# A change to a kernel

A Trainium2 kernel in raw Bass. Each change is traced through the code before it is run; then its result is given, and at the end why.

## The inputs

From the reference program:

~~~python
kernel_name = 'mk_prb_d2_jaxref_r8_e3fe69'
~~~

The reference program's inputs, by name, type and shape:

~~~text
L0_attn_x: float32 [8, 512, 128]
L0_attn_Wqkv: float32 [384, 128]
L0_attn_bqkv: float32 [384]
L0_attn_gq: float32 [128]
L0_attn_gk: float32 [128]
L0_attn_Wout: float32 [128, 128]
L0_attn_bout: float32 [128]
L0_attn_gout: float32 [128]
L0_ffn_weight: float32 [128, 128]
L0_ffn_bias: float32 [128]
L1_attn_key: float32 [256, 2, 128]
L1_attn_value: float32 [256, 2, 128]
L1_attn_mag_q: float32 []
L1_attn_dir_q: float32 [128, 128]
L1_attn_A_q: float32 [8, 128]
L1_attn_B_q: float32 [128, 8]
L1_attn_bias_q: float32 [128]
L1_attn_mag_v: float32 []
L1_attn_dir_v: float32 [128, 128]
L1_attn_A_v: float32 [8, 128]
L1_attn_B_v: float32 [128, 8]
L1_attn_bias_v: float32 [128]
L1_attn_k_w: float32 [128, 128]
L1_attn_k_b: float32 [128]
L1_attn_out_w: float32 [128, 128]
L1_attn_out_b: float32 [128]
L1_ffn_w_gate: float32 [16, 128]
L1_ffn_w1_e: float32 [16, 64, 128]
L1_ffn_w3_e: float32 [16, 64, 128]
L1_ffn_w2_e: float32 [16, 128, 64]
L1_ffn_w1_s: float32 [128, 128]
L1_ffn_w3_s: float32 [128, 128]
L1_ffn_w2_s: float32 [128, 128]
~~~

## The kernel

This version passes the check below. Parts that the changes do not touch are left out, as marked.

~~~python
from contextlib import ExitStack
import numpy as np
import concourse.bass as bass
from concourse import mybir
ALU = mybir.AluOpType
ACT = mybir.ActivationFunctionType
AX_X = mybir.AxisListType.X
F32 = mybir.dt.float32
F32R = mybir.dt.float32r
I32 = mybir.dt.int32
P = 128
NB, L, D = 8, 512, 128
NJ = L // P
NT = NB * NJ
H, HD = 16, 8
MXB = 32
NBLK = D // MXB
FP6_MAX = 7.5
FP6_MAGIC = 1.5 * 2.0 ** 20
NE, EF = 16, 64
NG, EG = 4, NE // 4
TOPG, TOPK = 2, 4
NH = NT // 2
NPAIR = 6
NS = NE * EF // P + 1
FW = NS * P
QKV = 3 * D
QKVG = QKV + NE
RANK = 8
LN_EPS = 1e-5
RMS_EPS = 1.1920929e-07
DEN_EPS = 1e-6
ROUTE_EPS = 1e-6
SCALE = HD ** -0.5
NSLOT = 2 * NJ
TH = NB // 2
NBIAS = QKV + 2 * D + QKVG
NROOT = 5 * NJ
EXP_BITS = 0x7F800000
MARK = -2.0
def build(nc, d, out):
    with ExitStack() as ctx:
        def sb(name, shape, dt=F32):
            return ctx.enter_context(nc.sbuf_tensor(name, shape, dt))
        early = ctx.enter_context(ExitStack())
        def sba(name, shape, dt=F32):
            return early.enter_context(nc.sbuf_tensor(name, shape, dt))
        def bank(name):
            return ctx.enter_context(nc.psum_tensor(name, [P, 512], F32))
        def sem(name):
            return ctx.enter_context(nc.semaphore(name))
        def bc(ap, axis, n):
            ap = ap.unsqueeze(axis)
            shape = list(ap.shape)
            shape[axis] = n
            return ap.to_broadcast(shape)
        def f32(ap):
            return ap.bitcast(F32)
        def after(eng, s, n):
            if isinstance(n, int) and n <= 0:
                return
            eng.wait_ge(s, n)
        x = sb("x", [P, NB, NJ, D])
        ident = sb("ident", [P, P])
# ... lines 65 to 137 left out
        T0, T1, Q0, Q1, VK, ND0, ND1, Q2 = (
            bank(n) for n in ("T0", "T1", "Q0", "Q1", "VK", "ND0", "ND1", "Q2"))
        QB = (Q0, Q1)
        def tiles(b):
            return b[:, :].rearrange("p (j f) -> p j f", j=NJ)
        ld_x = [sem(f"ld_x{n}") for n in range(3)]
# ... lines 144 to 183 left out
        LNV, RSQ = 4, 5
# ... lines 185 to 221 left out
        l1_kept = sem("l1_kept")
        early.close()
        routing = ctx.enter_context(ExitStack())
        def sbr(name, shape, dt=F32):
            return routing.enter_context(nc.sbuf_tensor(name, shape, dt))
        sc = sbr("sc", [P, NT, NE])
        pairs = sbr("pairs", [P, NH * NG, NPAIR])
        gs = sbr("gs", [P, NH * NG])
        cmp_gt = sbr("cmp_gt", [P, NH, NG, NG])
        cmp_eq = sbr("cmp_eq", [P, NH, NG, NG])
        rank = sbr("rank", [P, NH * NG])
        allowed = sbr("allowed", [P, NH * NG])
        minus1 = sbr("minus1", [P, NH * NG])
        sa = sbr("sa", [P, NH, NE])
        masked = sbr("masked", [P, NH, NE])
        top = sbr("top", [P, NH, 8])
        chosen = sbr("chosen", [P, NH, NE])
        wsel = sbr("wsel", [P, NH, NE])
        wsum = sbr("wsum", [P, 3, NH])
        comb2 = sbr("comb2", [P, NT, 2 * NE])
        routing.close()
        prod_pv = sb("prod_pv", [P, 2, NB, D])
        psum_p = sb("psum_p", [P, 2, TH, H])
        att = sb("att", [P, TH, D])
        attT = sb("attT", [P, TH, P])
        yT = sb("yT", [P, TH, P])
        fin = sb("fin", [P, 2, TH, D])
        sg = sb("sg", [P, 2, 512])
        sgc = sb("sgc", [P, 2, 512])
        hid = sb("hid", [P, 3, 512])
        sel = sb("sel", [P, NJ, NS - 1, P], F32R)
        combT = sb("combT", [P, NB, P], F32R)
        prod_qk = sb("prod_qk", [P, 2, NB, D])
        scr = sb("scr", [P, 2, TH, NB, H])
        smax = sb("smax", [P, TH, H])
        prob = sb("prob", [P, TH, NB, H])
        r_sig = sem("r_sig")
        r_step = sem("r_step")
        comb2_ready = sem("comb2_ready")
        combT_ps = sem("combT_ps")
        combT_ready = sem("combT_ready")
        sel_zeroed = sem("sel_zeroed")
        g_ps = sem("g_ps")
        u_ps = sem("u_ps")
        c_ps = sem("c_ps")
        sg_ready = sem("sg_ready")
        sgc_ready = sem("sgc_ready")
        hid_ready = sem("hid_ready")
        y_ps = sem("y_ps")
        yT_ready = sem("yT_ready")
        qk_prod = sem("qk_prod")
        qk_red = sem("qk_red")
        s_max = sem("s_max")
        s_sub = sem("s_sub")
        p_ready = sem("p_ready")
        pv_prod = sem("pv_prod")
        pv_red = sem("pv_red")
        p_sum = sem("p_sum")
        att_ready = sem("att_ready")
        attT_ps = sem("attT_ps")
        attT_ready = sem("attT_ready")
        yback_ps = sem("yback_ps")
        fin_ready = sem("fin_ready")
        fin_free = sem("fin_free")
        xTs_free = sem("xTs_free")
        stored = sem("stored")
        STEPS = NB + 4
        DEPTH = 5
        def chunk(i, k):
            c = i - k
            return c if not isinstance(i, int) or 0 <= c < NB else None
        def run(i, k, part):
            c = chunk(i, k)
            if c is not None:
                part(c)
        LAST_L1 = NB - 3
        def run_next(i, k, part):
            c = chunk(i, k)
            if c is not None and not (isinstance(c, int) and c >= LAST_L1):
                part(c)
        def run_end(i, k, part):
            c = chunk(i, k)
            if isinstance(c, int) and c >= LAST_L1:
                part(c)
        def l1_bank(c, j):
            if isinstance(c, int) and c >= LAST_L1:
                return (Q2, Q0, Q1)[(NJ * (c - LAST_L1) + j) % 3]
            return Q2
        def pipeline(eng, step, last_step=None):
            for i in range(STEPS - 1):
                step(i)
            (last_step or step)(STEPS - 1)
        def at(i, n):
            return isinstance(i, int) and i == n
        def after_first(i):
            return not isinstance(i, int) or i > 0
        def before_last(i):
            return not isinstance(i, int) or i < STEPS - 1
        def upto(c):
            return min(c, NB) if isinstance(c, int) else c
        def slots(eng, slot):
            for n in range(NSLOT):
                slot(n, n // 2, n % 2)
        COMB_SLICE = 3
        def comb_bank(h):
            return (T0, Q2)[h]
        def side(half, s):
            return (half + s) % 2
        def follow(n, j, half):
            if isinstance(n, int) and n == NSLOT - 1:
                return None
            return (j, 1) if half == 0 else (j + 1, 0)
        def blocks(t):
            return t[:, :, :].rearrange("p j (g f) -> p (j g) f", f=MXB)
        def settle(eng):
            eng.sem_inc(waited[eng.engine], 1)
        block = ctx.enter_context(nc.Block())
        @block.sync
        def _(sp):
            xv = d["x"].rearrange("b (j p) f -> p b j f", p=P)
            sp.dma_start(x[:, 0], xv[:, 0]).then_inc(ld_x[0], 16)
            sp.dma_start(wqkv_raw[:, :], d["wqkvT"]).then_inc(ld_w0, 16)
            sp.dma_start(rope_c[:, :, 0, :], d["c_cos"]).then_inc(ld_rope, 16)
            sp.dma_start(x[:, 1], xv[:, 1]).then_inc(ld_x[1], 16)
            sp.wait_ge(ld_w0, 48)
            sp.dma_start(x[:, 2:NB], xv[:, 2:NB]).then_inc(ld_x[2], 16)
            sp.dma_start(wraw[:, 0:FW - P], d["w1T"]).then_inc(ld_w1, 16)
            sp.dma_start(wraw[:, FW - P:FW], d["w1sT"]).then_inc(ld_w1, 16)
            sp.dma_start(w2[:, 0:NS - 1, :], d["w2T"].rearrange("(s p) h -> p s h", p=P)).then_inc(ld_w2, 16)
            sp.dma_start(w2[:, NS - 1, :], d["w2sT"]).then_inc(ld_w2, 16)
            sp.dma_start(wout2[:, :], d["wout2T"]).then_inc(ld_w2, 16)
            sp.dma_start(bout2[:, :], d["bout2"].rearrange("(p a) -> p a", a=1)).then_inc(ld_w2, 16)
            sp.dma_start(tri[:, :, :], d["c_tri"]).then_inc(ld_tri, 16)
            sp.sem_inc(xTs_free, 1)
            sp.sem_inc(fin_free, 2)
            for b in range(NB):
                sp.wait_ge(xn2T_hi, b + 1)
                settle(sp)
                sp.dma_start(f32(xT_hi[:, b]), f32(xTs_hi[:, :, :])).then_inc(xT_kept, 16)
                sp.wait_ge(xn2T_lo, b + 1)
                settle(sp)
                sp.dma_start(f32(xT_lo[:, b]), f32(xTs_lo[:, :, :])).then_inc(xT_kept, 16)
                sp.wait_ge(xT_kept, 32 * b + 32)
                sp.sem_inc(xTs_free, 1)
            ov = out.rearrange("b (j p) f -> p b j f", p=P)
            def slot(n, j, half):
                sp.wait_ge(fin_ready, n + 1)
                settle(sp)
                sp.dma_start(ov[:, TH * half:TH * half + TH, j, :], fin[:, half]).then_inc(stored, 16)
                sp.wait_ge(stored, 16 * n + 16)
                sp.sem_inc(fin_free, 1)
            slots(sp, slot)
        def exp_of(act):
            def run(n, half):
                act.wait_ge(s_sub, n + 1)
                after(act, pv_prod, TH * n)
                after(act, p_sum, 2 * n)
                act.activation(prob[:, :, :, :], scr[:, half], ACT.Exp, scale=SCALE).then_inc(p_ready, 1)
            return run
        @block.scalar
        def _(act):
            act.dma_start(wd[:, :], d["w_ffn"]).then_inc(ld_w0, 16)
            act.dma_start(b_sel[:, :], d["c_bsel"]).then_inc(ld_const, 16)
            act.dma_start(ident[:, :], d["c_ident"]).then_inc(ld_const, 16)
            act.dma_start(rope_s[:, :, 0, :], d["c_sin"]).then_inc(ld_rope, 16)
            act.dma_start(wout[:, :], d["woutT"]).then_inc(ld_w0, 16)
            act.dma_start(headmask[:, :], d["c_headmask"]).then_inc(ld_const, 16)
            act.dma_start(headsel[:, :], d["c_headsel"]).then_inc(ld_const, 16)
            def evac(dst, src, wait, free, signal, count=1):
                act.wait_ge(*wait)
                for f in free:
                    after(act, *f)
                act.activation(dst, src, ACT.Copy).then_inc(signal, count)
            def weights_l0():
                act.wait_ge(ld_w0, 48)
                act.activation(wqkv_hi[:, :], wqkv_raw[:, :], ACT.Copy).then_inc(wqkv_hi_ready, 1)
                act.wait_ge(ld_bias, 16 * 4)
                act.wait_ge(ld_const, 64)
                act.activation(b_hi.bitcast(F32R), b_raw, ACT.Copy, scale=b_sel[:, 0:1]).then_inc(b_hi_ready, 1)
            def vu_squares():
                act.wait_ge(vu_ready, 2)
                for n in range(2):
                    a = act.activation(vu_sq[:, n, :], w_l1[:, 2 * n * D:(2 * n + 1) * D], ACT.Square,
                                       accum_out=vu_ss[:, n:n + 1])
                a.then_inc(vu_sq_ready, 1)
            def vu_norm():
                act.wait_ge(vu_norm_ps, 1)
                act.activation(vu_n[:, 0, :], T1[:, 0:2], ACT.Sqrt).then_inc(vu_root, 1)
            def high_part(dst, src, *ready):
                act.wait_ge(*ready[:2])
                act.activation(dst, src, ACT.Copy).then_inc(ready[2], 1)
            def weights_of_step(i):
                if at(i, 2):
                    vu_squares()
                if at(i, 3):
                    vu_norm()
                if at(i, 4):
                    high_part(wl1_hi[:, :], w_l1[:, :], wl1_scaled, 1, wl1_hi_ready)
                if at(i, STEPS - 3):
                    high_part(w1_hi[:, :], wraw[:, :], ld_w1, 32, w1_hi_ready)
            def load_w3():
                act.wait_ge(w1_ready, 1)
                act.dma_start(wraw[:, 0:FW - P], d["w3T"]).then_inc(ld_w3, 16)
                act.dma_start(wraw[:, FW - P:FW], d["w3sT"]).then_inc(ld_w3, 16)
            def normalise_tiles(dst, src, k, which):
                for j in which:
                    a = act.activation(dst[:, j, :], src[:, j, :], ACT.Identity, bias=shift[:, k, j:j + 1],
                                       scale=root[:, 4, k * NJ + j:k * NJ + j + 1])
                return a
            def xn_tiles(c):
                after(act, mx_y, c)
                normalise_tiles(xn, x[:, c], 0, range(NJ)).then_inc(xn_ready, 1)
            def xn2_tiles(half):
                return lambda c: normalise_tiles(xn2, x[:, c], 1, (2 * half, 2 * half + 1)).then_inc(xn2_ready, 1)
            def xnT_hi_evac(c):
                evac(xnT_hi[:, :, :], tiles(T0), (xnT_ps, c + 1), [], xnT_hi_ready)
            def xdT_evac(c):
                evac(xdT[:, :, :], tiles(T1), (xdT_ps, c + 1), [], xdT_ready)
            def qfT_evac(c):
                evac(qfT[:, :, :], tiles(T1), (qfT_ps, c + 1), [], qfT_ready)
            def attnT_evac(c):
                evac(attnT[:, :, :], tiles(T0), (attnT_ps, c + 1), [], attnT_ready)
            def xn2T_hi_evac(c):
                evac(xTs_hi[:, :, :], tiles(T1), (xn2T_ps, c + 1), [(xTs_free, c + 1)], xn2T_hi)
            def qkv_tile(j):
                def part(c):
                    q = QB[j % 2]
                    act.wait_ge(qkv_rope, NJ * c + j + 1)
                    if j == 0:
                        after(act, vk_ps, c)
                    for n in range(2):
                        act.activation(q[:, n * D:(n + 1) * D], q[:, n * D:(n + 1) * D], ACT.Square,
                                       accum_out=ss[:, 2 * j + n:2 * j + n + 1])
                    act.activation(v_ext[:, j, 0:D], q[:, 2 * D:QKV], ACT.Copy).then_inc(qkv_act, 1)
                return part
            def out_squares(c):
                act.wait_ge(out_ps, c + 1)
                for j in range(NJ):
                    a = act.activation(sq_dump[:, j, :], ND0[:, j * D:(j + 1) * D], ACT.Square,
                                       accum_out=ss[:, 2 * NJ + j:2 * NJ + j + 1])
                a.then_inc(out_sq, 1)
            def l1_tile(j):
                def part(c):
                    evac(qkv2[:, c, j, :], l1_bank(c, j)[:, 0:QKVG], (l1_ps, NJ * c + j + 1), [], l1_kept)
                return part
            def step(i):
# ... lines 468 to 486 left out
                run(i, 1, qkv_tile(2))
                if isinstance(i, int) and i == STEPS - 2:
                    high_part(w3_hi[:, :], wraw[:, :], ld_w3, 32, w3_hi_ready)
                    return
# ... lines 491 to 496 left out
                if at(i, 1):
                    evac(wdT[:, :], ND1[:, 0:P], (wdT_ps, 1), [], wdT_ready)
                if at(i, STEPS - 3):
                    load_w3()
            def sigmoid(h):
                act.wait_ge(l1_kept, NH * (h + 1))
                b = slice(TH * h, TH * h + TH)
                act.activation(sc[:, NH * h:NH * h + NH, :],
                               qkv2[:, b, :, QKV:QKVG].rearrange("p b j e -> p (b j) e"),
                               ACT.Sigmoid).then_inc(r_sig, 1)
# ... lines 507 to 523 left out
            sigmoid(1)
            exp_done = exp_of(act)
            def combT_evac(h):
                act.wait_ge(combT_ps, h + 1)
                act.activation(combT[:, TH * h:TH * h + TH, :], tiles(comb_bank(h)), ACT.Copy)\
                    .then_inc(combT_ready, 1)
            combT_evac(0)
            def slot(n, j, half):
                for s in range(NS):
                    act.wait_ge(g_ps, NS * n + s + 1)
                    if s >= 2:
                        act.wait_ge(sgc_ready, (NS - 1) * n + s - 1)
                    else:
                        after(act, hid_ready, NS * n + s - 1)
                    act.activation(sg[:, side(half, s), :], QB[side(half, s)][:, :], ACT.Silu).then_inc(sg_ready, 1)
                    if s == 1:
                        exp_done(n, half)
                        yT_evac(n)
                    if at(n, 0) and s == COMB_SLICE:
                        combT_evac(1)
                    if s == 8:
                        evac(attT[:, :, :], tiles(Q2), (attT_ps, n + 1), [], attT_ready)
            def yT_evac(n):
                if isinstance(n, int) and n == 0:
                    return
                act.wait_ge(y_ps, NS * n)
                act.activation(yT[:, :, :], tiles(VK), ACT.Identity, bias=bout2[:, 0:1]).then_inc(yT_ready, 1)
            act.wait_ge(ld_w2, 64)
            slots(act, slot)
            yT_evac(NSLOT)
        @block.gpsimd
        def _(pool):
            pool.memset(ones_raw[:, :], 1.0).then_inc(ones_set, 1)
            pool.memset(v_ext[:, :, D:D + 1], 1.0).then_inc(ones_set, 1)
            pool.memset(f32(bias2[:, :]), 0.0).then_inc(bias_zeroed, 1)
            at = 0
            for name, w in (("bqkv", QKV), ("bout", D), ("bffn", D)):
                pool.dma_start(b_raw[:, at:at + w], d[name].partition_broadcast(2)).then_inc(ld_bias, 16)
                at += w
            pool.dma_start(b_raw[:, at:at + QKVG], d["bl1"].partition_broadcast(2)).then_inc(ld_bias, 16)
            for n, g in enumerate(("gq", "gk")):
                pool.dma_start(g_qk[:, n, :], d[g].partition_broadcast(P)).then_inc(ld_gain, 16)
            pool.dma_start(g_out[:, :], d["gout"].partition_broadcast(P)).then_inc(ld_gain, 16)
# ... lines 567 to 576 left out
            def mx_over_scale(c):
                pool.wait_ge(xn_ready, c + 1)
                pool.wait_ge(mx_scale, 3 * c + 3)
                pool.tensor_tensor(blocks(mxy), blocks(xn), bc(amax[:, 2, :], 2, MXB), ALU.mult)\
                    .then_inc(mx_y, 1)
            def mx_round(c):
                pool.wait_ge(mx_m, 2 * c + 2)
                pool.tensor_tensor(mxy[:, :, :], mxy[:, :, :], mxm[:, :, :], ALU.add).then_inc(mx_q, 1)
                pool.wait_ge(mx_q, 2 * c + 1)
                pool.tensor_tensor(mxy[:, :, :], mxy[:, :, :], mxm[:, :, :], ALU.subtract).then_inc(mx_q, 1)
                pool.wait_ge(mx_q, 2 * c + 2)
                after(pool, xdT_ps, c)
                pool.tensor_tensor(blocks(xd), blocks(mxy), bc(amax[:, 1, :], 2, MXB), ALU.mult)\
                    .then_inc(xd_ready, 1)
            def rope_add(c):
                pool.wait_ge(qkv_rope, NJ * c + NJ)
                after(pool, feat_ready, c)
                pool.tensor_tensor(rope_ab[:, :, :, :].rearrange("p j n f -> p j (n f)"), rope_a[:, :, :],
                                   rope_b[:, :, :], ALU.add).then_inc(rope_sum, 1)
            def residual(c):
                pool.wait_ge(l0_ready, c + 1)
                settle(pool)
                pool.tensor_tensor(x[:, c], x[:, c], l0_sum[:, :, :], ALU.add).then_inc(x1_ready, 1)
            def step(i):
                run(i, 1, mx_over_scale)
                run(i, 3, residual)
                run(i, 1, mx_round)
                run(i, 1, rope_add)
            pipeline(pool, step)
            def product_qk(n, t, j, half):
                after(pool, qk_red, TH * n + t - 1)
                settle(pool)
                pool.tensor_tensor(prod_qk[:, t % 2], bc(qkv2[:, TH * half + t, j, 0:D], 1, NB),
                                   qkv2[:, :, j, D:2 * D], ALU.mult).then_inc(qk_prod, 1)
            def products_pv(n, j):
                pool.wait_ge(p_ready, n + 1)
                for t in range(TH):
                    u = TH * n + t
                    after(pool, pv_red, u - 1)
                    settle(pool)
                    pool.tensor_tensor(
                        prod_pv[:, t % 2].rearrange("p b (h e) -> p b h e", e=HD),
                        bc(prob[:, t], 3, HD),
                        qkv2[:, :, j, 2 * D:QKV].rearrange("p b (h e) -> p b h e", e=HD),
                        ALU.mult).then_inc(pv_prod, 1)
            pool.wait_ge(l1_kept, NT)
            pool.memset(f32(sel[:, :, :, :]), 0.0).then_inc(sel_zeroed, 1)
            pool.wait_ge(sel_zeroed, 1)
            for j in range(NJ):
                pool.dma_start(sel[2 * NE * j:2 * NE * (j + 1), j], d["c_sel"]).then_inc(ld_sel, 16)
            for t in range(TH):
                product_qk(0, t, 0, 0)
            pool.wait_ge(comb2_ready, 2)
            def normalise(n):
                pool.wait_ge(p_sum, 2 * n + 2)
                pool.wait_ge(pv_red, TH * n + TH)
                heads = lambda a: a[:, :, :].rearrange("p t (h e) -> p t h e", e=HD)
                pool.tensor_tensor(heads(att), heads(att), bc(psum_p[:, 1], 3, HD), ALU.mult)\
                    .then_inc(att_ready, 1)
            def slot(n, j, half):
                nxt = follow(n, j, half)
                def next_qk(t):
                    if nxt is not None:
                        product_qk(n + 1, t, *nxt)
                next_qk(0)
                next_qk(1)
                products_pv(n, j)
                next_qk(2)
                next_qk(3)
                normalise(n)
            slots(pool, slot)
        @block.tensor
        def _(pe):
            def transposes(bank_, src, n=NJ, rows=P, signal=None):
                for j in range(n):
                    t = pe.transpose(bank_[0:rows, j * P:(j + 1) * P], src(j), ident[:, :])
                t.then_inc(signal, 1)
            def mm(o, lhsT, rhs, start, stop):
                return pe.matmul(o, lhsT, rhs, start=start, stop=stop)
            pe.wait_ge(ld_const, 64)
            pe.wait_ge(ones_set, 2)
            def weights_l0():
                pe.wait_ge(bias_ready, 2)
                pe.wait_ge(wqkv_ready, 1)
                pe.wait_ge(ld_w0, 48)
            def weights_l1():
                pe.wait_ge(wd_ready, 1)
                pe.transpose(ND1[:, 0:P], wd[:, :], ident[:, :]).then_inc(wdT_ps, 1)
                pe.wait_ge(ld_dora, 160)
                for n in range(2):
                    t = mm(ND0[:, n * D:(n + 1) * D], A2[:, n, :], B2[:, n, :], True, True)
                t.then_inc(vu_ps, 1)
            def vu_norm():
                pe.wait_ge(vu_sq_ready, 1)
                mm(T1[:, 0:2], ones_raw[:, :], vu_ss[:, :], True, True).then_inc(vu_norm_ps, 1)
            def xd_transposes(c):
                pe.wait_ge(xd_ready, c + 1)
                if at(c, 1):
                    pe.wait_ge(vu_root, 1)
                transposes(T1, lambda j: xd[:, j, :], signal=xdT_ps)
            def xn_transposes(c):
                pe.wait_ge(xn_ready, c + 1)
                after(pe, attnT_ready, c - 1)
                transposes(T0, lambda j: xn[:, j, :], signal=xnT_ps)
            def qf_transposes(c):
                pe.wait_ge(feat_ready, c + 1)
                pe.wait_ge(xdT_ready, c + 1)
                transposes(T1, lambda j: qkf[:, j, 0, :], signal=qfT_ps)
            def value_product(c):
                pe.wait_ge(qkv_act, NJ * c + NJ)
                for j in range(NJ):
                    t = mm(VK[:, 0:D + 1], qkf[:, j, 1, :], v_ext[:, j, :], j == 0, j == NJ - 1)
                t.then_inc(vk_ps, 1)
            def xn2_transposes(i):
                def part(c):
                    pe.wait_ge(xn2_ready, 2 * c + 2)
                    pe.wait_ge(qfT_ready, upto(i - 1))
                    transposes(T1, lambda j: xn2[:, j, :], signal=xn2T_ps)
                return part
            def qkv_tile(j):
                def part(c):
                    q = QB[j % 2]
                    if j == 0:
                        pe.wait_ge(xnT_lo_ready, c + 1)
                    after(pe, qkv_act, NJ * c + j - 1)
                    mm(q[:, 0:QKV], ones2[:, :], bias_qkv, True, False)
                    mm(q[:, 0:QKV], xnT_hi[:, j, :], wqkv_hi[:, :], False, False)
                    mm(q[:, 0:QKV], xnT_hi[:, j, :], wqkv_lo[:, :], False, False)
                    mm(q[:, 0:QKV], xnT_lo[:, j, :], wqkv_hi[:, :], False, True).then_inc(qkv_ps, 1)
                return part
            def numerators(c):
                pe.wait_ge(vk_ready, c + 1)
                pe.wait_ge(qfT_ready, c + 1)
                after(pe, proj_scaled, c)
                for j in range(NJ):
                    mm(ND0[:, j * D:(j + 1) * D], qfT[:, j, :], vk_bd[:, 0:D], True, True)
                    t = mm(VK[:, 256 + j * H:256 + (j + 1) * H], qfT[:, j, :], vk_bd[:, D:D + H], True, True)
                t.then_inc(num_ps, 1)
            def attn_transposes(i):
                def part(c):
                    pe.wait_ge(attn_ready, c + 1)
                    pe.wait_ge(xnT_lo_ready, upto(i))
                    transposes(T0, lambda j: attn[:, j, :], signal=attnT_ps)
                return part
            def output_product(c):
                pe.wait_ge(attnT_ready, c + 1)
                mm(ND0[:, :], ones2[:, :], bc(bias_out, 1, NJ), True, False)
                for j in range(NJ):
                    t = mm(ND0[:, j * D:(j + 1) * D], attnT[:, j, :], wout[:, :], False, j == NJ - 1)
                t.then_inc(out_ps, 1)
            def ffn_product(c):
                pe.wait_ge(xdT_ready, c + 1)
                after(pe, l0_ready, c)
                if isinstance(c, int) and c == 0:
                    pe.wait_ge(wdT_ready, 1)
                mm(ND1[:, :], ones2[:, :], bc(bias_ffn, 1, NJ), True, False)
                for j in range(NJ):
                    t = mm(ND1[:, j * D:(j + 1) * D], xdT[:, j, :], wdT[:, :], False, j == NJ - 1)
                t.then_inc(ffn_ps, 1)
            def l1_tile(j):
                def part(c):
# ... lines 738 to 740 left out
                    if at(c, 0) and j == 0:
                        pe.wait_ge(wl1_ready, 1)
                    if isinstance(c, int) and c >= LAST_L1:
                        pe.wait_ge(l1_kept, max(NJ * c + j - 2, NJ * LAST_L1))
                        pe.wait_ge(qkv_act, NT)
                    elif j > 0:
                        pe.wait_ge(l1_kept, NJ * c + j)
                    mm(q[:, 0:QKVG], ones2[:, :], bias_l1, True, False)
                    mm(q[:, 0:QKVG], xTs_hi[:, j, :], wl1_hi[:, :], False, False)
                    mm(q[:, 0:QKVG], xTs_hi[:, j, :], wl1_lo[:, :], False, False)
                    mm(q[:, 0:QKVG], xTs_lo[:, j, :], wl1_hi[:, :], False, True).then_inc(l1_ps, 1)
                return part
            def step(i):
# ... lines 754 to 779 left out
            def comb_transposes(h):
                pe.wait_ge(comb2_ready, h + 1)
                transposes(comb_bank(h), lambda t: comb2[:, NJ * (TH * h + t):NJ * (TH * h + t + 1), :]
                           .rearrange("p j e -> p (j e)"), signal=combT_ps)
            comb_transposes(0)
            pe.wait_ge(combT_ready, 1)
            pe.wait_ge(ld_sel, 16 * NJ)
            pe.wait_ge(w1_ready, 1)
            pe.wait_ge(w3_ready, 1)
            pe.wait_ge(ld_w2, 64)
            pe.wait_ge(xT_kept, 32 * NB)
            UB = (T0, T1)
            CB = (ND0, ND1)
            def down(n, s):
                pe.wait_ge(hid_ready, NS * n + s + 1)
                if s == 0:
                    after(pe, yT_ready, n)
                mm(VK[:, :], w2[:, s, :], hid[:, s % 3, :], s == 0, s == NS - 1).then_inc(y_ps, 1)
            def down_two_before(n, s):
                if s >= 2:
                    down(n, s - 2)
                elif not (isinstance(n, int) and n == 0):
                    if s == 1:
                        attention_projection(n - 1)
                    down(n - 1, NS - 2 + s)
            def attention_transposes(n):
                pe.wait_ge(att_ready, n + 1)
                after(pe, fin_ready, n)
                transposes(Q2, lambda t: att[:, t, :], signal=attT_ps)
            def attention_projection(n):
                pe.wait_ge(attT_ready, n + 1)
                mm(VK[:, :], wout2[:, :], attT[:, :, :].rearrange("p t f -> p (t f)"), False, False)
            def output_transposes(n):
                if isinstance(n, int) and n == 0:
                    return
                pe.wait_ge(yT_ready, n)
                pe.wait_ge(attT_ready, n)
                transposes(Q2, lambda t: yT[:, t, :], signal=yback_ps)
            def slot(n, j, half):
                hi = xT_hi[:, TH * half:TH * half + TH, j, :]
                lo = xT_lo[:, TH * half:TH * half + TH, j, :]
                cT = combT[:, TH * half:TH * half + TH, :]
                for s in range(NS):
                    w = slice(s * P, (s + 1) * P)
                    after(pe, sg_ready, NS * n + s - 1)
                    g = QB[side(half, s)]
                    mm(g[:, :], w1_hi[:, w], hi, True, False)
                    mm(g[:, :], w1_hi[:, w], lo, False, False)
                    mm(g[:, :], w1_lo[:, w], hi, False, True).then_inc(g_ps, 1)
                    after(pe, hid_ready, NS * n + s - 1)
                    u = UB[side(half, s)]
                    mm(u[:, :], w3_hi[:, w], hi, True, False)
                    mm(u[:, :], w3_hi[:, w], lo, False, False)
                    mm(u[:, :], w3_lo[:, w], hi, False, True).then_inc(u_ps, 1)
                    if s < NS - 1:
                        mm(CB[side(half, s)][:, :], sel[:, j, s, :], cT, True, True).then_inc(c_ps, 1)
                    down_two_before(n, s)
                    if at(n, 0) and s == COMB_SLICE:
                        comb_transposes(1)
                    if s == 3:
                        output_transposes(n)
                    if s == NS - 1:
                        if at(n, 0):
                            pe.wait_ge(combT_ready, 2)
                        attention_transposes(n)
            slots(pe, slot)
            for s in range(2):
                down_two_before(NSLOT, s)
            output_transposes(NSLOT)
        @block.vector
        def _(dve):
            V = nc.vector
            def stats(k, signal):
                def part(c):
                    if k == 0 and isinstance(c, int):
                        dve.wait_ge(ld_x[min(c, 2)], 16)
                    if k == 1:
                        dve.wait_ge(x1_ready, c + 1)
                    for j in range(NJ):
                        t = V.bn_stats(bst[:, k, j, :], x[:, c, j, :])
                    t.then_inc(signal, 1)
                return part
            def ln_values(i):
                run(i, 0, lambda c: dve.wait_ge(stats1_ready, c + 1))
                run(i, 3, lambda c: dve.wait_ge(stats2_ready, c + 1))
                me, qe, mo, qo = (bst[:, :, :, n] for n in (1, 2, 4, 5))
                V.tensor_tensor(mv[:, 0], me, mo, ALU.add)
                V.tensor_tensor(mv[:, 1], me, mo, ALU.subtract)
                V.tensor_tensor(mv[:, 2], qe, qo, ALU.add).then_inc(ln_value, 1)
                dve.wait_ge(ln_value, LNV * i + 1)
                V.tensor_tensor(mv[:, 1], mv[:, 1], mv[:, 1], ALU.mult).then_inc(ln_value, 1)
                dve.wait_ge(ln_value, LNV * i + 2)
                V.tensor_scalar(mv[:, 1], mv[:, 1], 0.25, LN_EPS, ALU.mult, ALU.add).then_inc(ln_value, 1)
                dve.wait_ge(ln_value, LNV * i + 3)
                V.scalar_tensor_tensor(root[:, 0, 0:2 * NJ], mv[:, 2].rearrange("p n j -> p (n j)"), 1.0 / D,
                                       mv[:, 1].rearrange("p n j -> p (n j)"), ALU.mult, ALU.add)\
                    .then_inc(ln_value, 1)
            def rms_values(i):
                run(i, 1, lambda c: dve.wait_ge(qkv_act, NJ * c + NJ))
                run(i, 2, lambda c: dve.wait_ge(out_sq, c + 1))
                V.tensor_scalar(root[:, 0, 2 * NJ:NROOT], ss[:, :], 1.0 / D, RMS_EPS, ALU.mult, ALU.add)\
                    .then_inc(rms_value, 1)
            def rsqrt(i):
# ... lines 883 to 890 left out
                dve.wait_ge(rsqrt_step, at + 3)
                V.scalar_tensor_tensor(root[:, 4, :], root[:, 3, :], 1.5, root[:, 2, :], ALU.add, ALU.mult)\
                    .then_inc(rsqrt_step, 1)
                dve.wait_ge(rsqrt_step, at + 4)
# ... lines 895 to 897 left out
            def weights_l0():
                k = [1]
                def done(ins):
                    ins.then_inc(w_step, 1)
                    k[0] += 1
                    dve.wait_ge(w_step, k[0])
# ... lines 904 to 914 left out
                done(V.tensor_tensor(m2, m2, m1, ALU.subtract))
                V.tensor_tensor(wb, grp(m2), bc(wmx_s[:, 0, :], 2, MXB), ALU.mult).then_inc(wd_ready, 1)
                dve.wait_ge(wqkv_hi_ready, 1)
                V.tensor_tensor(wqkv_lo[:, :], wqkv_raw[:, :], f32(wqkv_hi[:, :]), ALU.subtract)\
# ... lines 919 to 939 left out
            def vu_sum():
                dve.wait_ge(vu_ps, 1)
                dve.wait_ge(ld_dora, 160)
                for n in range(2):
                    V.tensor_tensor(w_l1[:, 2 * n * D:(2 * n + 1) * D], dir2[:, n, :], ND0[:, n * D:(n + 1) * D],
                                    ALU.add).then_inc(vu_ready, 1)
            def vu_scaled(k):
                dve.wait_ge(vu_root, 1)
                V.tensor_scalar(vu_n[:, 1, :], vu_n[:, 0, :], 1e-8, None, ALU.add).then_inc(w_step, 1)
                dve.wait_ge(w_step, k + 1)
                V.reciprocal(vu_n[:, 2, :], vu_n[:, 1, :]).then_inc(w_step, 1)
# ... lines 951 to 957 left out
            def low_part(dst, src, hi, hi_ready, ready):
                dve.wait_ge(hi_ready, 1)
                V.tensor_tensor(dst, src, f32(hi), ALU.subtract).then_inc(ready, 1)
# ... lines 961 to 970 left out
            def pairs_of(ap):
                return ap.rearrange("p (f r) -> p f r", r=2)
            def xnT_lo_part(c):
                dve.wait_ge(xnT_hi_ready, c + 1)
                V.tensor_tensor(xnT_lo[:, :, :], tiles(T0), f32(xnT_hi[:, :, :]), ALU.subtract)\
                    .then_inc(xnT_lo_ready, 1)
            def mx_maxima(c):
                dve.wait_ge(xn_ready, c + 1)
                V.tensor_reduce(amax[:, 0, :], blocks(xn), AX_X, ALU.max, apply_absolute_value=True)\
                    .then_inc(mx_scale, 1)
            def mx_scales(c):
                dve.wait_ge(mx_scale, 3 * c + 1)
                V.tensor_scalar(amax[:, 1, :], amax[:, 0, :], 1.0 / FP6_MAX, 1e-30, ALU.mult, ALU.max)\
                    .then_inc(mx_scale, 1)
                dve.wait_ge(mx_scale, 3 * c + 2)
                V.reciprocal(amax[:, 2, :], amax[:, 1, :]).then_inc(mx_scale, 1)
            def mx_magic(c):
                dve.wait_ge(mx_y, c + 1)
                V.tensor_scalar(mxm[:, :, :].bitcast(I32), mxy[:, :, :].bitcast(I32), EXP_BITS, None,
                                ALU.bitwise_and).then_inc(mx_m, 1)
                dve.wait_ge(mx_m, 2 * c + 1)
                V.tensor_scalar(mxm[:, :, :], mxm[:, :, :], 1.0, FP6_MAGIC, ALU.max, ALU.mult)\
                    .then_inc(mx_m, 1)
            def rope_tile(j):
                def part(c):
                    q = QB[j % 2]
                    dve.wait_ge(qkv_ps, NJ * c + j + 1)
                    V.tensor_tensor(rope_a[:, j, :], q[:, 0:2 * D],
                                    rope_c[:, j].rearrange("p n f -> p (n f)"), ALU.mult)
                    V.tensor_tensor(pairs_of(rope_b[:, j, :]), pairs_of(q[:, 0:2 * D])[:, :, ::-1],
                                    pairs_of(rope_s[:, j].rearrange("p n f -> p (n f)")), ALU.mult)\
                        .then_inc(qkv_rope, 1)
                return part
            def features(c):
                dve.wait_ge(rope_sum, c + 1)
                V.scalar_tensor_tensor(qkf[:, :, :, :].rearrange("p j n f -> p (j n) f"),
                                       rope_ab[:, :, :, :].rearrange("p j n f -> p (j n) f"), 0.0,
                                       bc(root[:, 4, 2 * NJ:4 * NJ], 2, D), ALU.max, ALU.mult)\
                    .then_inc(feat_ready, 1)
            def head_blocks(c):
                dve.wait_ge(vk_ps, c + 1)
                V.tensor_tensor(vk_bd[:, 0:D], VK[:, 0:D], headmask[:, :], ALU.mult)
                V.tensor_scalar(vk_bd[:, D:D + H], headsel[:, :], VK[:, D:D + 1], None, ALU.mult)\
                    .then_inc(vk_ready, 1)
            def attention(c):
                dve.wait_ge(num_ps, c + 1)
                V.tensor_scalar(den[:, 0], VK[:, 256:256 + NJ * H].rearrange("p (j h) -> p j h", h=H), DEN_EPS,
                                None, ALU.add).then_inc(den_step, 1)
                dve.wait_ge(den_step, 2 * c + 1)
                V.reciprocal(den[:, 1], den[:, 0]).then_inc(den_step, 1)
# ... lines 1021 to 1025 left out
            def projection_scaled(c):
                for j in range(NJ):
                    t = V.scalar_tensor_tensor(l0_sum[:, j, :], ND0[:, j * D:(j + 1) * D],
                                               root[:, 4, 4 * NJ + j:4 * NJ + j + 1], g_out[:, :],
                                               ALU.mult, ALU.mult)
                t.then_inc(proj_scaled, 1)
            def plus_ffn(c):
                dve.wait_ge(proj_scaled, c + 1)
                dve.wait_ge(ffn_ps, c + 1)
                V.tensor_tensor(l0_sum[:, :, :], l0_sum[:, :, :], tiles(ND1), ALU.add).then_inc(l0_ready, 1)
            def xn2T_lo_part(c):
                dve.wait_ge(xn2T_hi, c + 1)
                V.tensor_tensor(xTs_lo[:, :, :], tiles(T1), f32(xTs_hi[:, :, :]), ALU.subtract)\
                    .then_inc(xn2T_lo, 1)
            def step(i):
# ... lines 1041 to 1071 left out
                run(i, 0, stats(0, stats1_ready))
                run(i, 3, stats(1, stats2_ready))
                if before_last(i):
                    ln_values(i)
                    rms_values(i)
                if at(i, 1):
                    vu_sum()
            def scores(n, t, half):
                u = TH * n + t
                dve.wait_ge(qk_prod, u + 1)
                if t == 0:
                    after(dve, p_ready, n - 1)
                V.tensor_reduce(scr[:, half, t], prod_qk[:, t % 2].rearrange("p b (h e) -> p b h e", e=HD), AX_X,
                                ALU.add).then_inc(qk_red, 1)
            def less_max(n, half):
                dve.wait_ge(qk_red, TH * n + TH)
                V.tensor_reduce(smax[:, :, :], scr[:, half].rearrange("p t b h -> p t h b"), AX_X, ALU.max)\
                    .then_inc(s_max, 1)
                dve.wait_ge(s_max, n + 1)
                V.tensor_tensor(scr[:, half], scr[:, half], bc(smax[:, :, :], 2, NB), ALU.subtract)\
                    .then_inc(s_sub, 1)
            def values(n, t):
                u = TH * n + t
                dve.wait_ge(pv_prod, u + 1)
                if t == 0:
                    after(dve, attT_ps, n)
                V.tensor_reduce(att[:, t], prod_pv[:, t % 2].rearrange("p b f -> p f b"), AX_X, ALU.add)\
                    .then_inc(pv_red, 1)
            def sum_of_p(n):
                dve.wait_ge(p_ready, n + 1)
                after(dve, att_ready, n)
                V.tensor_reduce(psum_p[:, 0], prob[:, :, :, :].rearrange("p t b h -> p t h b"), AX_X, ALU.add)\
                    .then_inc(p_sum, 1)
            def over_sum(n):
                dve.wait_ge(p_sum, 2 * n + 1)
                V.reciprocal(psum_p[:, 1], psum_p[:, 0]).then_inc(p_sum, 1)
            r_done = [0]
            def done(ins):
                ins.then_inc(r_step, 1)
                r_done[0] += 1
                dve.wait_ge(r_step, r_done[0])
            def route(h):
                tiles_of = slice(NH * h, NH * h + NH)
                dve.wait_ge(r_sig, h + 1)
                dve.wait_ge(ld_tri, 16)
                s4 = sc[:, tiles_of, :].rearrange("p t (g e) -> p (t g) e", e=EG)
                V.tensor_tensor(pairs[:, :, 0:3], s4[:, :, 0:3], s4[:, :, 1:4], ALU.add)
                V.tensor_tensor(pairs[:, :, 3:5], s4[:, :, 0:2], s4[:, :, 2:4], ALU.add)
                done(V.tensor_tensor(pairs[:, :, 5:6], s4[:, :, 0:1], s4[:, :, 3:4], ALU.add))
                done(V.tensor_reduce(gs[:, :], pairs[:, :, :], AX_X, ALU.max))
                gv = gs[:, :].rearrange("p (t g) -> p t g", g=NG)
                V.tensor_tensor(cmp_gt[:, :, :, :], bc(gv, 2, NG), bc(gv, 3, NG), ALU.is_gt)
                done(V.tensor_tensor(cmp_eq[:, :, :, :], bc(gv, 2, NG), bc(gv, 3, NG), ALU.is_equal))
                flat = lambda a: a[:, :, :, :].rearrange("p t g f -> p t (g f)")
                done(V.tensor_tensor(flat(cmp_eq), flat(cmp_eq),
                                     bc(tri[:, :, :].rearrange("p g f -> p (g f)"), 1, NH), ALU.mult))
                done(V.tensor_tensor(flat(cmp_gt), flat(cmp_gt), flat(cmp_eq), ALU.add))
                done(V.tensor_reduce(rank[:, :], cmp_gt[:, :, :, :].rearrange("p t g f -> p (t g) f"), AX_X, ALU.add))
                done(V.tensor_scalar(allowed[:, :], rank[:, :], float(TOPG), None, ALU.is_lt))
                V.tensor_scalar(minus1[:, :], allowed[:, :], -1.0, None, ALU.add)
                by_group = lambda a: a[:, :, :].rearrange("p t (g e) -> p (t g) e", e=EG)
                done(V.tensor_tensor(by_group(sa), s4, bc(allowed[:, :], 2, EG), ALU.mult))
                done(V.tensor_tensor(by_group(masked), by_group(sa), bc(minus1[:, :], 2, EG), ALU.add))
                for t in range(NH):
                    m = V.max(top[:, t, :], masked[:, t, :])
# ... lines 1137 to 1142 left out
                done(V.tensor_tensor(wsel[:, :, :], chosen[:, :, :], sa[:, :, :], ALU.mult))
                done(V.tensor_reduce(wsum[:, 0, :], wsel[:, :, :], AX_X, ALU.add))
                done(V.tensor_scalar(wsum[:, 1, :], wsum[:, 0, :], ROUTE_EPS, None, ALU.add))
                done(V.reciprocal(wsum[:, 2, :], wsum[:, 1, :]))
                done(V.tensor_tensor(wsel[:, :, :], wsel[:, :, :], bc(wsum[:, 2, :], 2, NE), ALU.mult))
                done(V.tensor_copy(comb2[:, tiles_of, 0:NE].bitcast(F32R), wsel[:, :, :]))
                V.tensor_tensor(comb2[:, tiles_of, NE:2 * NE].bitcast(F32R), wsel[:, :, :], comb2[:, tiles_of, 0:NE], ALU.subtract)\
# ... lines 1150 to 1157 left out
            UB = (T0, T1)
            CB = (ND0, ND1)
            def weighted(n, s, k):
                if s < NS - 1:
                    dve.wait_ge(sg_ready, NS * n + s + 1)
                    dve.wait_ge(c_ps, (NS - 1) * n + s + 1)
                    V.tensor_tensor(sgc[:, k, :], CB[k][:, :], sg[:, k, :], ALU.mult)\
                        .then_inc(sgc_ready, 1)
            def hidden(n, s, k):
                if s < NS - 1:
                    dve.wait_ge(sgc_ready, (NS - 1) * n + s + 1)
                else:
                    dve.wait_ge(sg_ready, NS * n + s + 1)
                dve.wait_ge(u_ps, NS * n + s + 1)
                after(dve, y_ps, NS * n + s - 2)
                src = sgc if s < NS - 1 else sg
                V.tensor_tensor(hid[:, s % 3, :], UB[k][:, :], src[:, k, :], ALU.mult)\
                    .then_inc(hid_ready, 1)
            def residual(n, j, half):
                dve.wait_ge(yback_ps, n + 1)
                dve.wait_ge(fin_free, n + 1)
                V.tensor_tensor(fin[:, half], x[:, TH * half:TH * half + TH, j, :], tiles(Q2), ALU.add)\
                    .then_inc(fin_ready, 1)
            def slot(n, j, half):
                first = isinstance(n, int) and n == 0
                nxt = follow(n, j, half)
                before = (n - 1, j, 0) if half else (n - 1, j - 1, 1)
                for s in range(NS):
                    if s == 2:
                        if nxt is not None:
                            scores(n + 1, 1, nxt[1])
                        sum_of_p(n)
                    weighted(n, s, side(half, s))
                    if s == 0:
                        less_max(n, half)
                    if s in (1, 7, 8) and nxt is not None:
                        scores(n + 1, {1: 0, 7: 2, 8: 3}[s], nxt[1])
                    if s == 3:
                        over_sum(n)
                    if 3 <= s < 3 + TH:
                        values(n, s - 3)
                    if s == 4 and not first:
                        residual(*before)
                    hidden(n, s, side(half, s))
            slots(dve, slot)
            residual(NSLOT - 1, NJ - 1, 1)
def constants():
    f = np.float32
    inv_freq = (1.0 / f(10000.0) ** (np.arange(0, HD, 2, dtype=f) / f(HD))).astype(f)
    angle = np.outer(np.arange(L, dtype=f), inv_freq).astype(f).astype(np.float64)
    lay = lambda a: np.ascontiguousarray(np.tile(a, (1, H)).reshape(NJ, P, D).transpose(1, 0, 2)).astype(f)
    cos = np.repeat(np.cos(angle), 2, axis=1)
    sin = np.stack([-np.sin(angle), np.sin(angle)], axis=-1).reshape(L, HD)
    hs = np.kron(np.eye(H), np.ones((HD, 1))).astype(f)
    hm = np.kron(np.eye(H), np.ones((HD, HD))).astype(f)
    sel = np.zeros((2 * NE, NS - 1, P), f)
    for r in range(2 * NE):
        e = r % NE
        sel[r, e * EF // P, (e * EF) % P:(e * EF) % P + EF] = 1.0
    tri = np.broadcast_to(np.tril(np.ones((NG, NG), f), -1), (P, NG, NG))
    return {"c_ident": np.eye(P, dtype=f), "c_headmask": hm, "c_headsel": hs, "c_cos": lay(cos), "c_sin": lay(sin),
            "c_sel": sel, "c_bsel": np.array([[1, 0], [-1, 1]], f), "c_tri": np.ascontiguousarray(tri)}
def kernel(**inputs):
    import concourse.bacc as bacc
    from concourse.bass_utils import run_bass_kernel_spmd
    a = {k: np.asarray(v) for k, v in inputs.items()}
    t = lambda m: np.ascontiguousarray(m.T)
    arrays = {
        "x": a["L0_attn_x"],
# ... lines 1227 to 1244 left out
    d = {k: nc.dram_tensor(f"in_{k}", v.shape, mybir.dt.from_np(v.dtype), kind="ExternalInput").ap()
         for k, v in arrays.items()}
    out = nc.dram_tensor("out_x", (NB, L, D), F32, kind="ExternalOutput").ap()
# ... lines 1248 to 1251 left out
~~~

## The check

Each version is built for the chip and then run in the instruction-level simulator with its race detector on. The run must end, and the outputs must be finite and agree with the reference within bounds. A version can fail by a data race, a semaphore race, a deadlock, NaN or inf, wrong values, a read of memory that it has not written, or a refusal by the build. The simulator fills memory that was never written with NaN and refuses most reads of bytes that still belong to an earlier tile. The race detector takes semaphore waits and drains, with what follows from them, as order. Queue order serves between TensorE's matmuls and transposes, except in the row-tile case below; on another engine it does not order a compute instruction's write after an earlier compute instruction's read, whatever the distance. It also counts as data races, when nothing orders them, two engines on one PSUM bank and 32-partition quadrant, reads included; two matmuls from different row tiles of one tiling mode into one bank and quadrant; and two Pool instructions in which different Q7 cores both read or both write the same 16 partitions, the cores being counted from each operand's start partition. A wait on an engine's compute instruction covers its earlier compute instructions. Most reads of SBUF or PSUM bytes last written under another tensor's name are refused, padding included.

## Change 1, to the kernel above

~~~diff
--- before.py
+++ after.py
@@ -240,12 +240,13 @@
         wsum = sbr("wsum", [P, 3, NH])
         comb2 = sbr("comb2", [P, NT, 2 * NE])
         routing.close()
-        prod_pv = sb("prod_pv", [P, 2, NB, D])
+        prod_pv01 = sb("prod_pv01", [P, 2, NB, D])
         psum_p = sb("psum_p", [P, 2, TH, H])
-        att = sb("att", [P, TH, D])
         attT = sb("attT", [P, TH, P])
         yT = sb("yT", [P, TH, P])
         fin = sb("fin", [P, 2, TH, D])
+        prod_pv23 = sb("prod_pv23", [P, 2, NB, D])
+        prod_pv = lambda t: (prod_pv01, prod_pv23)[t // 2][:, t % 2]
         sg = sb("sg", [P, 2, 512])
         sgc = sb("sgc", [P, 2, 512])
         hid = sb("hid", [P, 3, 512])
@@ -275,10 +276,9 @@
         s_sub = sem("s_sub")
         p_ready = sem("p_ready")
         pv_prod = sem("pv_prod")
-        pv_red = sem("pv_red")
+        pv_T = sem("pv_T")
+        p_normal = sem("p_normal")
         p_sum = sem("p_sum")
-        att_ready = sem("att_ready")
-        attT_ps = sem("attT_ps")
         attT_ready = sem("attT_ready")
         yback_ps = sem("yback_ps")
         fin_ready = sem("fin_ready")
@@ -542,7 +542,7 @@
                     if at(n, 0) and s == COMB_SLICE:
                         combT_evac(1)
                     if s == 8:
-                        evac(attT[:, :, :], tiles(Q2), (attT_ps, n + 1), [], attT_ready)
+                        evac(attT[:, :, :], tiles(Q2), (pv_T, TH * n + TH), [], attT_ready)
             def yT_evac(n):
                 if isinstance(n, int) and n == 0:
                     return
@@ -609,13 +609,16 @@
                 pool.tensor_tensor(prod_qk[:, t % 2], bc(qkv2[:, TH * half + t, j, 0:D], 1, NB),
                                    qkv2[:, :, j, D:2 * D], ALU.mult).then_inc(qk_prod, 1)
             def products_pv(n, j):
-                pool.wait_ge(p_ready, n + 1)
+                pool.wait_ge(p_sum, 2 * n + 2)
+                pool.tensor_tensor(prob[:, :, :, :], prob[:, :, :, :], bc(psum_p[:, 1], 2, NB), ALU.mult)\
+                    .then_inc(p_normal, 1)
+                pool.wait_ge(p_normal, n + 1)
                 for t in range(TH):
                     u = TH * n + t
-                    after(pool, pv_red, u - 1)
+                    after(pool, pv_T, u - TH + 1)
                     settle(pool)
                     pool.tensor_tensor(
-                        prod_pv[:, t % 2].rearrange("p b (h e) -> p b h e", e=HD),
+                        prod_pv(t).rearrange("p b (h e) -> p b h e", e=HD),
                         bc(prob[:, t], 3, HD),
                         qkv2[:, :, j, 2 * D:QKV].rearrange("p b (h e) -> p b h e", e=HD),
                         ALU.mult).then_inc(pv_prod, 1)
@@ -627,12 +630,6 @@
             for t in range(TH):
                 product_qk(0, t, 0, 0)
             pool.wait_ge(comb2_ready, 2)
-            def normalise(n):
-                pool.wait_ge(p_sum, 2 * n + 2)
-                pool.wait_ge(pv_red, TH * n + TH)
-                heads = lambda a: a[:, :, :].rearrange("p t (h e) -> p t h e", e=HD)
-                pool.tensor_tensor(heads(att), heads(att), bc(psum_p[:, 1], 3, HD), ALU.mult)\
-                    .then_inc(att_ready, 1)
             def slot(n, j, half):
                 nxt = follow(n, j, half)
                 def next_qk(t):
@@ -643,7 +640,6 @@
                 products_pv(n, j)
                 next_qk(2)
                 next_qk(3)
-                normalise(n)
             slots(pool, slot)
         @block.tensor
         def _(pe):
@@ -802,10 +798,14 @@
                     if s == 1:
                         attention_projection(n - 1)
                     down(n - 1, NS - 2 + s)
-            def attention_transposes(n):
-                pe.wait_ge(att_ready, n + 1)
-                after(pe, fin_ready, n)
-                transposes(Q2, lambda t: att[:, t, :], signal=attT_ps)
+            def values(n, t):
+                pe.wait_ge(pv_prod, TH * n + t + 1)
+                if t == 0:
+                    after(pe, fin_ready, n)
+                for b in range(NB):
+                    m = pe.matmul(Q2[:, t * D:(t + 1) * D], prod_pv(t)[:, b, :], ident[:, :], is_transpose=True,
+                                  start=t == 0 and b == 0, stop=t == TH - 1 and b == NB - 1)
+                m.then_inc(pv_T, 1)
             def attention_projection(n):
                 pe.wait_ge(attT_ready, n + 1)
                 mm(VK[:, :], wout2[:, :], attT[:, :, :].rearrange("p t f -> p (t f)"), False, False)
@@ -838,10 +838,10 @@
                         comb_transposes(1)
                     if s == 3:
                         output_transposes(n)
-                    if s == NS - 1:
+                    if s >= NS - TH:
                         if at(n, 0):
                             pe.wait_ge(combT_ready, 2)
-                        attention_transposes(n)
+                        values(n, s - (NS - TH))
             slots(pe, slot)
             for s in range(2):
                 down_two_before(NSLOT, s)
@@ -1090,16 +1090,9 @@
                 dve.wait_ge(s_max, n + 1)
                 V.tensor_tensor(scr[:, half], scr[:, half], bc(smax[:, :, :], 2, NB), ALU.subtract)\
                     .then_inc(s_sub, 1)
-            def values(n, t):
-                u = TH * n + t
-                dve.wait_ge(pv_prod, u + 1)
-                if t == 0:
-                    after(dve, attT_ps, n)
-                V.tensor_reduce(att[:, t], prod_pv[:, t % 2].rearrange("p b f -> p f b"), AX_X, ALU.add)\
-                    .then_inc(pv_red, 1)
             def sum_of_p(n):
                 dve.wait_ge(p_ready, n + 1)
-                after(dve, att_ready, n)
+                after(dve, p_normal, n)
                 V.tensor_reduce(psum_p[:, 0], prob[:, :, :, :].rearrange("p t b h -> p t h b"), AX_X, ALU.add)\
                     .then_inc(p_sum, 1)
             def over_sum(n):
@@ -1187,15 +1180,12 @@
                         if nxt is not None:
                             scores(n + 1, 1, nxt[1])
                         sum_of_p(n)
+                        over_sum(n)
                     weighted(n, s, side(half, s))
                     if s == 0:
                         less_max(n, half)
                     if s in (1, 7, 8) and nxt is not None:
                         scores(n + 1, {1: 0, 7: 2, 8: 3}[s], nxt[1])
-                    if s == 3:
-                        over_sum(n)
-                    if 3 <= s < 3 + TH:
-                        values(n, s - 3)
                     if s == 4 and not first:
                         residual(*before)
                     hidden(n, s, side(half, s))
~~~

### Trace

**Step 1. The hunks, in order.**
- SBUF: `prod_pv` is split into `prod_pv01` and `prod_pv23`, picked by a lambda. `att` goes. `sg` and what follows move up.
- Semaphores: `pv_T` and `p_normal` come in; `pv_red`, `att_ready` and `attT_ps` go.
- ACT: the `attT` evacuation waits `pv_T` at `TH * n + TH`.
- Pool: `products_pv` first scales `prob` in place, then writes four product buffers; `normalise` goes.
- PE: `attention_transposes` becomes `values(n, t)`, eight transposing matmuls per t into Q2 at s = 5..8 (NS = 9).
- DVE: `values` goes, `sum_of_p` waits `p_normal`, and `over_sum` moves to s == 2.

**Step 2. Where do the moved tensors land over the routing scratch?** Bytes per partition from the common base: sc 0–2048, pairs to 3584, gs 3840, cmp_gt 4864, cmp_eq 5888, rank 6144, allowed 6400, minus1 6656, sa 7680, masked 8704, top 9216, chosen 10240, wsel 11264, wsum 11456, comb2 11456–15552.

The new tensors are prod_pv01 0–8192, psum_p to 8704, attT to 10752, yT to 12800, fin to 16896, prod_pv23 16896–25088, then sg. `prod_pv01` and `psum_p` keep their addresses.
- `attT` covers top, chosen and part of wsel. ACT writes it after `pv_T`, which follows Pool products issued after `pool.wait_ge(comb2_ready, 2)`, so DVE's routing has ended.
- `yT` and `fin` cover comb2, last read by `comb_transposes(1)` in PE slot 0 at s == 3. `yT` is first written after `y_ps` reaches 9, and `fin` after `yback_ps` reaches 1; both are later PE instructions, and a wait covers earlier ones.
- `prod_pv23` begins beyond 15552, so writing t = 2 before PE has read comb2 harms nothing.

**Step 3. Space and the layer-0 region.** Growth is 8192 − 2048 = 6144 bytes; `prob` now ends at 74496 past the base. The persistent allocations before it are partly left out, so the total cannot be formed. The tensors from `sg` on also shift over early-scope addresses that are not printed. `prod_pv23` itself is written only after `l1_kept` at NT and `comb2_ready` at 2. No printed line shows a clash in the shifted tail, and it stays a residual uncertainty.

**Step 4. Is the in-place scaling legal and ordered?** `psum_p[:, 1]` is [P, 4, 16]; `bc(..., 2, NB)` gives [P, 4, 8, 16], the shape of `prob`. Both are SBUF, so Pool may use them, and every operand starts at partition 0, so each Q7 core stays on its own partitions.

In slot 0, ACT's exp raises `p_ready` to 1, DVE's sum raises `p_sum` to 1 and its reciprocal to 2. Pool waits `p_sum` 2, so the sum's read of `prob` has ended. It then waits `p_normal` 1 before the products read `prob`; the Trainium skill says consecutive Pool instructions are not a barrier, and this wait meets that. In slot 1, exp waits `pv_prod` 4 and `p_sum` 2: the Pool readers and writer and the DVE reader are all behind it.

**Step 5. Does `psum_p` get overwritten too soon?** At n = 1, DVE waits `p_normal` 1. That covers Pool's read of `psum_p[:, 1]`, and through `p_sum` 2 also the earlier reciprocal's read of `psum_p[:, 0]`. `over_sum` still waits `p_sum` at 2n + 1. At n = 7 the values are 7, 15 and 16, consistent with two increments per slot.

**Step 6. Are the product buffers reused safely?** The lambda gives t = 0, 1 in 01 and t = 2, 3 in 23, so four distinct slots. The wait is `pv_T` ≥ u − 3. For u = 0..3 it is skipped; for u = 4 it is 1, exactly the transposes of u = 0; for u = 31 it is 28, those of u = 27. PE waits `pv_prod` 4n + t + 1 before reading. Every buffer is written under its own name before that read.

**Step 7. Does the accumulation in Q2 hold?** Each output is 128 columns, four in one 512-column bank. Only t = 0, b = 0 carries `start`. By the Trainium skill's PSUM rules that clears the written bits over the whole bank for the quadrants written, all four here. Then t = 0, b = 1 adds; t = 1, b = 0 finds clear bits and overwrites; b = 1..7 add.

Could a transpose refuse to accumulate? The skill's never-accumulates statement covers 1- and 2-byte elements; `prod_pv` and `ident` are F32, and an fp32 transpose is recorded as setting its bits. The skill does not state its addition outright, so this remains the weak point. The operand order matches out = in.T @ identity, and operand and output dtypes agree. The result is the feature-by-token sum over b, the same layout that transposing `att` gave. Scaling `prob` before the sum is algebraically the same.

**Step 8. Who else is on Q2?** In slot 0, comb bank 1 is Q2; `combT_ready` 2 is awaited at s = 5. In slot n, `output_transposes(n)` at s = 3 waits `attT_ready` n. DVE's residual reads Q2, and `values(n, 0)` waits `fin_ready` n. `output_transposes` lies outside s = 5..8, so no other start falls inside the open group. ACT reads after `pv_T` 4n + 4, the last group of matmuls; the next Q2 write waits `attT_ready` n + 1. After the last slot, `output_transposes(NSLOT)` waits 8. The bank is closed on both sides.

**Step 9. Can the new waits form a cycle?** In slot n, DVE s = 0 yields `s_sub`, ACT s = 1 yields `p_ready`, DVE s = 2 yields both `p_sum` increments, Pool then multiplies, and PE at s = 5 consumes. DVE's s = 2 first needs `scores(n + 1, 1)`; Pool supplies it with `next_qk(1)` ahead of `products_pv`. `next_qk(2)` waits `qk_red` 4n + 5, given at DVE s = 1; `next_qk(3)` waits 4n + 6, given at s = 2.

Pool's products for n need at most `pv_T` 4n, from PE slot n − 1. PE at s = 5 also waits `fin_ready` n, set by DVE at s = 4 after PE s = 3. ACT's s = 8 evacuation waits PE s = 8, whose waits concern s ≤ 7 work. In the next slot `attention_projection(n)` waits `attT_ready` n + 1, already reachable. No edge points backward.

**Step 10. Semaphores and stale names.** `pv_T` is raised only by PE, `p_normal` only by Pool. Printed uses of `att`, `pv_red`, `att_ready` and `attT_ps` all go with their blocks. The `attT` overwrite at s = 8 follows PE's projection of the previous slot, because `pv_T` is raised later on PE.

**Step 11. Weighing.** The riskiest new access is the accumulating fp32 transpose in Q2; `start=t == 0 and b == 0`, with the wait on `fin_ready`, closes it under the bank-wide clear. What remains is whether such a transpose adds, plus the unseen space total. The forecast is a pass.

Verdict before the run: it passes the check (chance of passing: 77 in 100).

### Result

The version passed the check.

## Why change 1 passed

A near version failed with a data race:

~~~text
RaceCondition: Single-core race (core 0)
WRITE(prod_pv) without proper synchronization with prior op READ(comb2) which is PE instruction #631, but this WRITE is only synchronized with PE instructions through #614.
Prior Instruction I-2161 :  PE Matmult wait:S[comb2_ready]>=2 out=[dt.float32@Q2_set:[[512, 128], [1, 128]]] in=[dt.float32@ident_set:[[128, 128], [1, 128]], dt.float32@comb2_set+512:[[1024, 128], [1, 128]]] start_tensor_calc=True stop_tensor_calc=True is_transpose=True tile_size=(128, 128) tile_position=(0, 0) 
[cut]
~~~

From that version to this one:

~~~diff
--- before.py
+++ after.py
@@ -241,9 +241,11 @@
         comb2 = sbr("comb2", [P, NT, 2 * NE])
         routing.close()
-        prod_pv = sb("prod_pv", [P, TH, NB, D])
+        prod_pv01 = sb("prod_pv01", [P, 2, NB, D])
         psum_p = sb("psum_p", [P, 2, TH, H])
         attT = sb("attT", [P, TH, P])
         yT = sb("yT", [P, TH, P])
         fin = sb("fin", [P, 2, TH, D])
+        prod_pv23 = sb("prod_pv23", [P, 2, NB, D])
+        prod_pv = lambda t: (prod_pv01, prod_pv23)[t // 2][:, t % 2]
         sg = sb("sg", [P, 2, 512])
         sgc = sb("sgc", [P, 2, 512])
@@ -617,5 +619,5 @@
                     settle(pool)
                     pool.tensor_tensor(
-                        prod_pv[:, t].rearrange("p b (h e) -> p b h e", e=HD),
+                        prod_pv(t).rearrange("p b (h e) -> p b h e", e=HD),
                         bc(prob[:, t], 3, HD),
                         qkv2[:, :, j, 2 * D:QKV].rearrange("p b (h e) -> p b h e", e=HD),
@@ -802,5 +804,5 @@
                     after(pe, fin_ready, n)
                 for b in range(NB):
-                    m = pe.matmul(Q2[:, t * D:(t + 1) * D], prod_pv[:, t, b, :], ident[:, :], is_transpose=True,
+                    m = pe.matmul(Q2[:, t * D:(t + 1) * D], prod_pv(t)[:, b, :], ident[:, :], is_transpose=True,
                                   start=t == 0 and b == 0, stop=t == TH - 1 and b == NB - 1)
                 m.then_inc(pv_T, 1)
~~~

The easiest place to break was the scratch freed by `routing.close()`. By the code's shapes, counted without padding, `comb2` holds bytes 11456–15552 past the common base. PE still reads its second half in slot 0, in `comb_transposes(1)` at `s == COMB_SLICE`.

The near version's single `prod_pv` of `[P, TH, NB, D]` spanned 0–16384. The message names a WRITE of `prod_pv` against the PE read at `comb2_set+512`, which is 13504–14016. The message prints no id for the write, but by this layout only the t = 3 product (12288–16384) covers those bytes. Pool was ordered with PE only through #614, and the read is #631. In slot 0 `after(pool, pv_T, u - TH + 1)` gives −3 to 0 and is skipped. `comb2_ready` orders Pool after DVE's write of `comb2`, not after PE's read.

The passing version puts `prod_pv23` after `fin`, at 16896–25088, so no product meets `comb2`. `yT` and `fin` take that room instead. Their first writes wait for `y_ps` at 9 and `yback_ps` at 1, raised by later PE instructions.

The deciding rule is the check's: between engines, semaphore waits and drains, with what follows from them, are order, and a wait on an engine's compute instruction covers its earlier compute instructions.

The trace in hindsight. Step 2 decided it: it placed `comb2` at 11456–15552, `prod_pv23` at 16896, and closed `yT` and `fin` through later PE instructions. Step 11 ranked the accumulating transpose in Q2 as the riskiest access, while the near version's run shows that the storage under `comb2` was what broke.

The pass settles, for the build and simulator, that the fp32 transposes add up in Q2 and that the space suffices. It also settles that the checker met no clash in the shifted tail that step 3 left open. Accumulating transposes on a chip: not run.

Step 2 leaned on `comb2_ready`, whose increment is among the left-out lines of `route`; step 3 leaned on allocations that are not printed.

To carry over. When a buffer grows over a closed scope's storage, lay out old and new bytes and find the last reader on every engine. A wait on the old tensor's producer does not order a new write after another engine's read of it.
